# A change to a kernel

A Trainium2 kernel in raw Bass. Each change is traced through the code before it is run; then its result is given, and at the end why.

## The kernel

This version passes the check below. Parts that the changes do not touch are left out, as marked.

~~~python
import concourse.bass as bass
from concourse import mybir
from contextlib import ExitStack, contextmanager
def gps_layer_program(nc, x, src, dst, edge_weight, w_gnn, w_qkv, w_out, gamma, w_router, w_up, w_down,
                      x_out, support_table, edge_table, norm_table):
    f32, i32, u8 = mybir.dt.float32, mybir.dt.int32, mybir.dt.uint8
    ALU, ACT, AX = mybir.AluOpType, mybir.ActivationFunctionType, mybir.AxisListType
    L = 128
    N, D = x.shape
    T = 25
    P = N // T
    E = src.shape[0]
    C = E // P
    DC = D // L
    HEADS, DH = 8, 32
    HPC = L // DH
    XP = w_router.shape[1]
    H = w_up.shape[3] // 2
    HB = H // 2
    HC = -(-H // L)
    HL = H - (HC - 1) * L
    EPS = 1e-05
    SCALE = DH ** -0.5
    ROUND = 1.5 * 2.0 ** 23
    GU = 8
# ... lines 26 to 34 stand in the diff
    ctx = ExitStack()
    with ctx:
        def sb(name, shape, dt=f32):
            return ctx.enter_context(nc.sbuf_tensor(name, shape, dt))
        def sem(name):
            return ctx.enter_context(nc.semaphore(name))
# ... lines 41 to 44 left out
        onehot = norm_all[:, GU * D:GU * (D + P)].rearrange("p (k n) -> p k n", k=GU)
        accf = acc[:, :, :].rearrange("p t d -> p (t d)")
        normf = norm_all[0:P, :]
        ident = sb("ident", [L, L])
        upper = sb("upper", [P, P])
        ones = sb("ones", [P, L])
        lane_row = sb("lane_row", [L, L])
        lane_no = lane_row[:, 0:P]
        chunk_tile = sb("chunk_tile", [1, NCH], i32)
        block_expert = sb("block_expert", [1, NBLK], i32)
        small = sb("small", [L, 960])
        WUP, WDN = XP * DC * 2 * H, XP * HC * D
        arena = sb("arena", [L, WUP + WDN])
        wup = arena[:, 0:WUP]
        wdn = arena[:, WUP:WUP + WDN]
        at = [0]
        def carve(cols, rows=L):
            a = at[0]
            at[0] += cols
            assert at[0] <= WUP + WDN
            return arena[0:rows, a:a + cols]
        src_i, dst_i = carve(C, P).bitcast(i32), carve(C, P).bitcast(i32)
        wgt = carve(C, P)
        tile_of = carve(C, P)
        row_of = carve(C, P)
# ... lines 70 to 79 stand in the diff
        row_in = [carve(D, P), carve(D, P)]
# ... lines 81 to 98 stand in the diff
            wat[0] += cols
            assert wat[0] <= WORK
            return work[:, a:a + cols]
        X = [wcarve(D), wcarve(D)]
        XT = wcarve(DC * L).rearrange("p (c n) -> p c n", c=DC)
        silu = wcarve(H).rearrange("p (a n) -> p a n", a=2)
        G = [wcarve(H), wcarve(H)]
# ... lines 106 to 112 stand in the diff
        so = [0]
        def s_carve(cols, rows=L):
            a = so[0]
            so[0] += cols
            assert so[0] <= 960
            return small[0:rows, a:a + cols]
        tile_no = s_carve(T)
        count = s_carve(T, P)
        first_slot = s_carve(T, P)
        blocks = s_carve(T)
        blocks_to = s_carve(T)
        stats6 = s_carve(6 * T, P)
        stats = stats6.rearrange("p (t s) -> p t s", s=6)
        mean = s_carve(T, P)
        spread = s_carve(T, P)
        rstd = s_carve(T, P)
# ... lines 129 to 131 left out
        kneg = s_carve(DC)
        krec = s_carve(DC)
        wr_sb = s_carve(DC * XP).rearrange("p (c n) -> p c n", c=DC)
        gate = s_carve(2 * T, P).rearrange("p (k t) -> p k t", k=2)
# ... lines 136 to 142 stand in the diff
        block_node = s_carve(NBLK)
        block_empty = s_carve(NBLK)
        TX = T * XP
        rw = work[0:P, 0:7 * TX + 4 * T]
# ... lines 147 to 156 left out
        ps = ctx.enter_context(nc.psum_tensor("ps", [L, 8, 512], f32))
# ... lines 158 to 161 left out
        s_zfill = sem("s_zfill")
        s_recs = sem("s_recs")
        s_support_out = sem("s_support_out")
        s_wup = sem("s_wup")
        s_const = sem("s_const")
        s_pool = sem("s_pool")
        s_dve = sem("s_dve")
        s_act = sem("s_act")
# ... lines 170 to 175 stand in the diff
        std_ready = sem("std_ready")
        xn_ready = sem("xn_ready")
        xnT_psum = sem("xnT_psum")
        xnT_ready = sem("xnT_ready")
        proj_ready = sem("proj_ready")
        proj_free_act = sem("proj_free_act")
# ... lines 182 to 187 left out
        kmaxb_ready = sem("kmaxb_ready")
        kshift_psum = sem("kshift_psum")
        kshift_ready = sem("kshift_ready")
# ... lines 191 to 196 stand in the diff
        q_staged = sem("q_staged")
        qT_psum = sem("qT_psum")
# ... lines 199 to 207 stand in the diff
        chunk_added = sem("chunk_added")
        norm_ready = sem("norm_ready")
        rT_psum = sem("rT_psum")
# ... lines 211 to 214 left out
        expert_map_ready = sem("expert_map_ready")
# ... lines 216 to 235 left out
        def apart(eng):
            eng.sem_inc(s_idle, 1)
        class Steps:
            def __init__(self, eng, s):
                self.eng, self.s, self.n = eng, s, 0
            def mark(self, ins):
                ins.then_inc(self.s, 1)
                self.n = self.n + 1
                return self.n
            def wait(self, but=0):
                self.eng.wait_ge(self.s, self.n - but)
            def link(self, ins):
                self.mark(ins)
                self.wait()
            def link_apart(self, ins):
                self.link(ins)
                apart(self.eng)
            @contextmanager
            def loop(self, start, end, per):
                base = self.n
                with self.eng.Fori(start, end) as i:
                    self.n = base + (i - start) * per
                    yield i
                self.n = base + (end - start) * per
        block = ctx.enter_context(nc.Block())
        support_rows = support_table.rearrange("(p t) d -> p (t d)", t=T)
        edge_rows = edge_table.rearrange("(q c) r -> q (c r)", c=NCH)
# ... lines 263 to 267 left out
        def _(sp):
            sp.dma_start(src_i, src.rearrange("(p c) -> p c", c=C)).then_inc(s_edges, 16)
            sp.dma_start(dst_i, dst.rearrange("(p c) -> p c", c=C)).then_inc(s_edges, 16)
            sp.dma_start(wgt, edge_weight.rearrange("(p c) -> p c", c=C)).then_inc(s_edges, 16)
            sp.dma_start(accf[0:SPLIT], x_rows[0:SPLIT]).then_inc(s_x, 16)
            sp.dma_start(accf[SPLIT:P], x_rows[SPLIT:P]).then_inc(s_x2, 16)
            sp.dma_start(wqkvg[:, :, 0:D], w_gnn.rearrange("(c p) n -> p c n", p=L)).then_inc(s_w, 16)
            wq = w_qkv.rearrange("(c p) n -> p c n", p=L)
            sp.dma_start(wqkvg[:, :, D:2 * D], wq[:, :, 2 * D:3 * D]).then_inc(s_w, 16)
            sp.dma_start(wqkvg[:, :, 2 * D:4 * D], wq[:, :, 0:2 * D]).then_inc(s_w, 16)
            sp.dma_start(wout_sb, w_out.rearrange("(c p) n -> p c n", p=L)).then_inc(s_w, 16)
# ... lines 279 to 301 stand in the diff
            for g in range(T // GB):
                sp.wait_ge(norm_ready, GB * (g + 1))
                cols = slice(g * GB * D, (g + 1) * GB * D)
                sp.dma_start(norm_rows[0:SPLIT, cols], normf[0:SPLIT, cols]).then_inc(norm_out, 16)
                sp.dma_start(norm_rows[SPLIT:P, cols], normf[SPLIT:P, cols]).then_inc(norm_out, 16)
            sp.wait_ge(y_added, 16 * NBLK)
        @block.gpsimd
        def _(pool):
# ... lines 310 to 314 left out
            steps.wait()
# ... lines 316 to 319 left out
            pool.memset(ones[:], 1.0).then_inc(s_const, 1)
# ... lines 321 to 327 left out
                      allow_small_or_imprecise_dtypes=True).then_inc(s_const, 1)
            pool.iota(lane_row[:], [[1, L]], base=0, channel_multiplier=0,
                      allow_small_or_imprecise_dtypes=True).then_inc(s_const, 1)
# ... lines 331 to 362 stand in the diff
                            in_offset=bass.IndirectOffsetOnAxis(ap=stage_gidx[h][:, k % 4:k % 4 + 1], axis=0))\
                            .then_inc(gathered[k], 16)
            def take(j, k):
                steps.link_apart(pool.tensor_copy(stage_token[k][:], block_token[:, bass.ds(j, 1)]))
                pool.indirect_dma_start(
                    out=X[k], out_offset=None, in_=norm_table,
                    in_offset=bass.IndirectOffsetOnAxis(ap=stage_token[k][:], axis=0)).then_inc(x_loaded[k], 16)
            def give(j, k, first):
# ... lines 371 to 374 left out
                pool.indirect_dma_start(
                    out=x_out, out_offset=bass.IndirectOffsetOnAxis(ap=stage_dest[k][:], axis=0),
                    in_=Y[k], in_offset=None, compute_op=ALU.add).then_inc(y_added, 16)
            def turn(j, k, first, more):
# ... lines 379 to 383 left out
            pool.wait_ge(norm_out, 16 * 2 * (T // GB))
# ... lines 385 to 393 left out
            turn(NBLK - 1, 1, False, False)
        @block.scalar
        def _(act):
            steps = Steps(act, s_act)
# ... lines 398 to 406 stand in the diff
            def tile_T(bank):
                return ps[:, bank, 0:DC * P].rearrange("p (c n) -> p c n", c=DC)
            def copy_T(t, k):
                act.wait_ge(xnT_psum, 2 + t + 1)
                copy(row_T[k], tile_T(3 * k)).then_inc(xnT_ready, 1)
            def projections(t, k, more):
                if more:
# ... lines 414 to 420 stand in the diff
            with act.Fori(0, T // 2) as i:
                projections(2 * i, 0, True)
                projections(2 * i + 1, 1, True)
            projections(T - 1, 0, False)
            act.wait_ge(kshift_psum, 1)
            copy(kshift, ps[0:P, 1, 0:D]).then_inc(kshift_ready, 1)
            with act.Fori(0, T) as t:
                act.wait_ge(k_shifted, t + 1)
                act.activation(K[:, bass.ds(t * D, D)], K[:, bass.ds(t * D, D)], ACT.Exp).then_inc(k_exped, 1)
            act.wait_ge(q_ready, T)
            def stage_q(t, k):
                copy(row_in[k], Q[:, bass.ds(t * D, D)]).then_inc(q_staged, 1)
            def mixed(t, k):
                act.wait_ge(mix_psum, t + 1)
                act.activation(K[:, bass.ds(t * D, D)], ps[0:P, 3 * k + 1, 0:D], ACT.Copy).then_inc(mix_copied, 1)
            def attend(t, k, before, more):
# ... lines 437 to 439 left out
                copy(row_T[k], tile_T(3 * k)).then_inc(qT_ready, 1)
# ... lines 441 to 446 left out
                attend(2 * i + 2, 0, True, True)
            attend(T - 2, 1, True, True)
            attend(T - 1, 0, True, False)
# ... lines 450 to 455 stand in the diff
                act.wait_ge(rT_psum, t + 1)
                copy(rxT[:, k, :, :], ps[:, 4 + k, 0:DC * P].rearrange("p (c n) -> p c n", c=DC)).then_inc(rT_ready, 1)
            with act.Fori(0, T // 2) as i:
# ... lines 459 to 463 left out
            def xt_copy(j):
                act.wait_ge(xt_psum, j + 1)
                copy(XT, ps[:, 4, 0:DC * L].rearrange("p (c n) -> p c n", c=DC)).then_inc(xt_ready, 1)
# ... lines 467 to 469 left out
            def gt_copy(j):
                act.wait_ge(gT_psum, j + 1)
                copy(GT[:, 0:4, :], ps[:, 5, :].rearrange("p (c n) -> p c n", n=L)).then_inc(gT_act, 1)
# ... lines 473 to 475 left out
                xt_copy(j + 1)
                gt_copy(j)
            do_silu(NBLK - 1)
# ... lines 479 to 484 stand in the diff
            pe.matmul(ps[:, 3, 32:32 + T], ones[:], count, start=True, stop=True).then_inc(base_ready, 1)
            def transpose_rows(bank, rows):
                for c in range(DC):
                    mm = pe.transpose(ps[:, bank, c * P:(c + 1) * P], rows[:, c * L:(c + 1) * L], ident[0:P, 0:P])
                return mm
            pe.sem_inc(xnT_psum, 2)
# ... lines 491 to 494 left out
            def project(t, k, more):
# ... lines 496 to 498 left out
                pe.wait_ge(proj_free_act, t + 1)
                pe.wait_ge(proj_free_dve, t + 1)
                for n in range(2):
                    for c in range(DC):
                        mm = pe.matmul(ps[0:P, 3 * k + 1 + n, :], row_T[k][:, c, :], wqkvg[:, c, n * 512:(n + 1) * 512],
                                       start=(c == 0), stop=(c == DC - 1))
                mm.then_inc(proj_ready, 1)
# ... lines 506 to 511 left out
            for c in range(DC):
                mm = pe.transpose(ps[:, 0, c * P:(c + 1) * P], kmax[:, c * L:(c + 1) * L], ident[0:P, 0:P])
            mm.then_inc(kmaxT_ready, 1)
            pe.wait_ge(kmaxb_ready, 1)
            for c in range(DC):
                mm = pe.matmul(ps[0:P, 1, c * L:(c + 1) * L], kmaxb[:, c, :], ident[:], start=True, stop=True)
            mm.then_inc(kshift_psum, 1)
# ... lines 519 to 530 stand in the diff
                mm = pe.matmul(ps[:, 1, c * D:(c + 1) * D], ctxT[:, c, :], wout_sb[:, c, :], start=True, stop=True)
            mm.then_inc(mixw_psum, 1)
            pe.wait_ge(mixw_ready, 1)
# ... lines 534 to 536 left out
            def mix(t, k, more):
# ... lines 538 to 540 left out
                for c in range(DC):
                    mm = pe.matmul(ps[0:P, 3 * k + 1, 0:D], row_T[k][:, c, :], mix_w[:, c, :],
                                   start=(c == 0), stop=(c == DC - 1))
                mm.then_inc(mix_psum, 1)
# ... lines 545 to 547 left out
            with pe.Fori(1, T // 2) as i:
                for k in range(2):
                    pe.wait_ge(mix_copied, 2 * i + k - 1)
# ... lines 551 to 556 stand in the diff
                    pe.wait_ge(onehot_ready, i * GU + k + 1)
                    pe.wait_ge(gathered[k], 16 * (i + 1))
                    pe.wait_ge(chunk_added, i * GU + k + 1)
                    pe.matmul(ps[0:P, k % QK, 0:D], onehot[:, k, :], gbuf[:, k, :], start=True, stop=True)\
                        .then_inc(chunk_summed, 1)
            def transpose_x1(t):
                pe.wait_ge(norm_ready, t + 1)
                transpose_rows(4 + t % 2, norm[:, t, :]).then_inc(rT_psum, 1)
            transpose_x1(0)
            for t in range(T):
# ... lines 567 to 569 left out
                for c in range(DC):
                    mm = pe.matmul(ps[0:P, 6, t * XP:(t + 1) * XP], rxT[:, t % 2, c, :], wr_sb[:, c, :],
                                   start=(c == 0), stop=(c == DC - 1))
                mm.then_inc(logits_ready, 1)
# ... lines 574 to 579 stand in the diff
                    mm = pe.matmul(ps[:, 3, 0:2 * NBLK], lane_hot[k][:, t, :],
                                   block_hot[k][:, t, :, :].rearrange("p f j -> p (f j)"),
# ... lines 582 to 588 stand in the diff
                pe.wait_ge(x_loaded[k], 16 * turn)
                for c in range(DC):
                    mm = pe.transpose(ps[:, 4, c * L:(c + 1) * L], X[k][:, c * L:(c + 1) * L], ident[:])
                mm.then_inc(xt_psum, 1)
            def up(j, e):
                pe.wait_ge(xt_ready, j + 1)
                for n in range(4):
                    for c in range(DC):
                        mm = pe.matmul(ps[:, n, 0:HB], XT[:, c, :],
                                       wup[:, bass.ds(e * (DC * 2 * H) + (c * 2 * H + n * HB), HB)],
                                       start=(c == 0), stop=(c == DC - 1))
                mm.then_inc(h_ready, 1)
            def g_transpose(j, k):
                pe.wait_ge(g_ready, j + 1)
                for c in range(HC):
                    w = L if c < HC - 1 else HL
                    mm = pe.transpose(ps[0:w, 5 + c // 4, (c % 4) * L:(c % 4 + 1) * L], G[k][:, c * L:c * L + w], ident[:])
                mm.then_inc(gT_psum, 1)
            def down(j, e):
                pe.wait_ge(gT_act, j + 1)
                pe.wait_ge(gT_dve, j + 1)
                for c in range(HC):
                    w = L if c < HC - 1 else HL
                    mm = pe.matmul(ps[:, 7, 0:D], GT[0:w, c, :], wdn[0:w, bass.ds(e * (HC * D) + c * D, D)],
                                   start=(c == 0), stop=(c == HC - 1))
                mm.then_inc(y_psum, 1)
            def turn(j, k, loads, more):
# ... lines 616 to 634 left out
            pe.wait_ge(y_ready, NBLK - 1)
            down(NBLK - 1, expert(NBLK - 1))
        @block.vector
        def _(dve):
            v = nc.vector
# ... lines 640 to 647 stand in the diff
            dve.wait_ge(s_const, 10)
# ... lines 649 to 663 stand in the diff
                steps.link(v.tensor_scalar(blocks[:, 0:nb], blocks[:, 0:nb], ROUND, -ROUND, ALU.add, ALU.add))
                steps.link(v.tensor_tensor_scan(blocks_to[:, 0:nb], blocks[:, 0:nb], blocks[:, 0:nb], 0.0,
                                                ALU.add, ALU.max))
                steps.link(v.tensor_tensor(first_slot[:, 0:nb], blocks_to[0:P, 0:nb], blocks[0:P, 0:nb], ALU.subtract))
                steps.link(v.scalar_tensor_tensor(first_slot[:, 0:nb], first_slot[:, 0:nb], float(L),
# ... lines 669 to 693 stand in the diff
                return stats6[:, bass.ds(t * 6, 6)]
            def deviation(turn):
                steps.mark(v.tensor_tensor(mean, stats[:, :, 1], stats[:, :, 4], ALU.add))
                steps.mark(v.tensor_tensor(spread, stats[:, :, 1], stats[:, :, 4], ALU.subtract))
                steps.link(v.tensor_tensor(rstd, stats[:, :, 2], stats[:, :, 5], ALU.add))
                steps.mark(v.tensor_scalar(mean, mean, 0.5, None, ALU.mult))
                steps.mark(v.tensor_tensor(spread, spread, spread, ALU.mult))
                steps.link(v.tensor_scalar(rstd, rstd, 1.0 / D, EPS, ALU.mult, ALU.add))
                v.scalar_tensor_tensor(rstd, spread, 0.25, rstd, ALU.mult, ALU.add).then_inc(var_ready, 1)
                dve.wait_ge(std_ready, turn)
# ... lines 704 to 711 stand in the diff
                return a.rearrange("p (h d) -> p h d", h=HEADS)
            def normalise(t, k):
                dve.wait_ge(xnT_psum, t + 1)
                v.tensor_scalar(row_in[k], acc_tile(t), mean[:, bass.ds(t, 1)], rstd[:, bass.ds(t, 1)],
                                ALU.subtract, ALU.mult).then_inc(xn_ready, 1)
            def q_divide(t):
# ... lines 718 to 722 left out
                v.tensor_tensor(qt, qt, qrec.unsqueeze(2).broadcast_to([P, HEADS, DH]), ALU.mult).then_inc(q_ready, 1)
            def use_projections(t, k, before, more):
# ... lines 725 to 727 left out
                q, kk = ps[0:P, 3 * k + 2, 0:D], ps[0:P, 3 * k + 2, D:2 * D]
                steps.mark(v.tensor_reduce(qmax, by_head(q), AX.X, ALU.max))
                steps.link(v.tensor_copy(K[:, bass.ds(t * D, D)], kk))
                v.tensor_tensor(by_head(Q[:, bass.ds(t * D, D)]), by_head(q),
                                qmax.unsqueeze(2).broadcast_to([P, HEADS, DH]), ALU.subtract).then_inc(q_shifted, 1)
                steps.link(v.tensor_tensor(kmax, kk, kmax, ALU.max))
                dve.sem_inc(proj_free_dve, 1)
# ... lines 735 to 744 left out
            dve.sem_inc(kmaxT_ready, 1)
            dve.wait_ge(kmaxT_ready, 2)
            steps.link(v.tensor_reduce(kneg, ps[:, 0, 0:DC * P].rearrange("p (c n) -> p c n", c=DC), AX.X, ALU.max))
            v.tensor_copy(kmaxb, kneg.unsqueeze(2).broadcast_to([L, DC, P])).then_inc(kmaxb_ready, 1)
            dve.wait_ge(kshift_ready, 1)
            with dve.Fori(0, T) as t:
                kt = K[:, bass.ds(t * D, D)]
                v.tensor_tensor(kt, kt, kshift, ALU.subtract).then_inc(k_shifted, 1)
            dve.wait_ge(ctx_ready, 1)
# ... lines 754 to 764 stand in the diff
                steps.mark(v.tensor_scalar(mix_w[:, c, :], ps[:, 1, c * D:(c + 1) * D], krec[:, c:c + 1], None, ALU.mult))
            steps.wait()
            dve.sem_inc(mixw_ready, 1)
            with steps.loop(0, T, 1) as t:
                dve.wait_ge(mix_copied, t + 1)
# ... lines 770 to 803 stand in the diff
                for k in range(GU):
                    dve.wait_ge(chunk_summed, GU + i * GU + k + 1)
                    a = accf[:, bass.ds(tiles[k] * D, D)]
                    v.tensor_tensor(a, a, ps[0:P, k % QK, 0:D], ALU.add).then_inc(chunk_added, 1)
                    if more:
                        edge_rows_of((i + 1) * GU + k, k)
                    dve.wait_ge(chunk_added, QK + i * GU + k + 1)
            for k in range(GU):
                edge_rows_of(k, k)
            with dve.Fori(0, GTURNS - 1) as i:
# ... lines 814 to 826 stand in the diff
                return a.unsqueeze(2).broadcast_to([P, T, XP])
            def over_tiles(a):
                return a.unsqueeze(1).broadcast_to([P, T, XP])
            steps.link(v.tensor_reduce(r1[0], lg, AX.X, ALU.max))
            v.tensor_tensor(probs, lg, over_experts(r1[0]), ALU.subtract).then_inc(var_ready, 1)
# ... lines 832 to 849 left out
            steps.wait()
            steps.link(v.tensor_tensor(both, first, second, ALU.add))
            for e in range(XP):
                steps.mark(v.tensor_tensor_scan(cum[:, :, e], both[:, :, e], both[:, :, e], 0.0, ALU.add, ALU.max))
            steps.wait()
            v.tensor_copy(count[:, 0:XP], cum[:, T - 1, :]).then_inc(pair_count_ready, 1)
            dve.wait_ge(pair_base_ready, 1)
# ... lines 857 to 862 stand in the diff
            for k, mine in enumerate((first, second)):
                steps.link(v.tensor_tensor(key, mine, place, ALU.mult))
                steps.link(v.tensor_reduce(slot, key, AX.X, ALU.add))
                steps.link(v.tensor_scalar(pair_block, slot, 1.0 / L, -0.5 + 0.5 / L, ALU.mult, ALU.add))
# ... lines 867 to 870 left out
                steps.mark(v.tensor_tensor(lane_hot[k], lane_row[0:P].unsqueeze(1).broadcast_to([P, T, L]),
                                           slot.unsqueeze(2).broadcast_to([P, T, L]), ALU.is_equal))
                steps.link(v.tensor_tensor(block_hot[k][:, :, 1, :], block_hot[k][:, :, 0, :],
                                           gate[:, k, :].unsqueeze(2).broadcast_to([P, T, NBLK]), ALU.mult))
# ... lines 875 to 882 stand in the diff
            steps.mark(v.tensor_scalar(block_empty, block_node, 0.0, float(N + 1), ALU.is_lt, ALU.mult))
            steps.link(v.tensor_scalar(block_token, block_node, 0.0, None, ALU.max))
            steps.link(v.tensor_tensor(block_node, block_node, block_empty, ALU.add))
            steps.link(v.tensor_scalar(block_empty, block_empty, 1.0 / (N + 1), lane, ALU.mult, ALU.mult))
            v.tensor_tensor(block_dest, block_node, block_empty, ALU.add).then_inc(blocks_ready, 1)
# ... lines 888 to 901 left out
            def turn(j, k, first):
# ... lines 903 to 914 left out
def kernel(x, src, dst, edge_weight, L0_gnn_W, L0_mix_Wqkv, L0_mix_Wout, L0_mix_gamma,
# ... lines 916 to 920 left out
    L = 128
    N, D = x.shape
    E = src.shape[0]
    XP, H, _ = L0_ffn_w1.shape
    HC = -(-H // L)
    T = 25
    w1, w2, w3 = (np.asarray(a) for a in (L0_ffn_w1, L0_ffn_w2, L0_ffn_w3))
    w_up = np.concatenate([w1, w3], axis=1).transpose(2, 0, 1).reshape(D // L, L, XP, 2 * H).transpose(1, 2, 0, 3)
    w_down = np.zeros((XP, HC * L, D), w2.dtype)
    w_down[:, :H, :] = w2.transpose(0, 2, 1)
    w_down = w_down.reshape(XP, HC, L, D).transpose(2, 0, 1, 3)
# ... lines 932 to 939 left out
    arrays, args = {}, []
    for name, a in ins.items():
        a = np.ascontiguousarray(a)
        arrays[f"in_{name}"] = a
        args.append(nc.dram_tensor(f"in_{name}", a.shape, _mybir.dt.from_np(a.dtype), kind="ExternalInput").ap())
# ... lines 945 to 951 stand in the diff
    return r.results[0]["x_out"][:N]
~~~

## The check

Each version is built for the chip and then run in the instruction-level simulator with its race detector on. The run must end, and the outputs must be finite and agree with the reference within bounds. A version can fail by a data race, a semaphore race, a deadlock, NaN or inf, wrong values, a read of memory that it has not written, or a refusal by the build. The simulator fills memory that was never written with NaN and refuses most reads of bytes that still belong to an earlier tile.

## Change 1, to the kernel above

~~~diff
--- before.py
+++ after.py
@@ -26,9 +26,11 @@
     GTURNS = -(-((E + T * (L - 1)) // L) // GU)
     NCH = GTURNS * GU
     NBLK = (2 * N + XP * (L - 1)) // L
-    SA, SB_ = 9, 8
+    SA, SB_ = 13, 12
     SU = SA + SB_
     STURNS = C // SU
+    SFIRST = 8
+    ROW = 128
     QK = 4
     GB = 5
     assert STURNS * SU == C and P * T == N and P * C == E and T % GB == 0 and T % 2 and NBLK % 2 == 0
@@ -70,10 +72,12 @@
         rank = carve(C, P)
         tmp = carve(C, P)
         tmp2 = carve(C, P)
-        mask = [carve(C // 4 + 1, P).bitcast(u8)[:, 0:C] for _ in range(GB)]
-        zeros = carve(NCH * 3)
-        chunk_no = carve(NCH, 1)
-        chunk_acc = carve(NCH, 1)
+        MW = C // 4 + 1
+        masks = carve(T * MW, P).bitcast(u8)
+        mask = [masks[:, b * 4 * MW:b * 4 * MW + C] for b in range(T)]
+        zeros = carve(NCH * 2)
+        chunk_no = carve(NCH, T)
+        chunk_reached = carve(NCH, T)
         wqkvg = carve(DC * 4 * D).rearrange("p (c n) -> p c n", c=DC)
         wout_sb = carve(DC * D).rearrange("p (c n) -> p c n", c=DC)
         gamma_sb = carve(D, P)
@@ -81,18 +85,22 @@
         row_T = [carve(DC * P).rearrange("p (c n) -> p c n", c=DC) for _ in range(2)]
         Q = carve(T * D, P)
         K = carve(T * D, P)
-        V = carve(T * D, P)
+        V = carve(T * DC * (L + 1), P)
+        V4 = V.rearrange("p (t c n) -> p t c n", c=DC, n=L + 1)
         kmax = carve(D, P)
         kshift = carve(D, P)
         kmaxb = carve(DC * P).rearrange("p (c n) -> p c n", c=DC)
+        context_sb = carve(DC * L).rearrange("p (c n) -> p c n", c=DC)
         ctxT = carve(DC * L).rearrange("p (c n) -> p c n", c=DC)
         mix_w = carve(DC * D).rearrange("p (c n) -> p c n", c=DC)
         WORK = 2 * D + DC * L + 3 * H + HC * L + 2 * D
         work = sb("work", [L, WORK])
-        rec_in = work[:, 0:NCH * 3]
-        gidx = work[:, NCH * 3:NCH * 4].bitcast(i32)
-        rec = work[0:P, NCH * 4:NCH * 4 + 3 * C]
-        slot_i = work[0:P, NCH * 4 + 3 * C:NCH * 4 + 4 * C].bitcast(i32)
+        rec_in = work[:, 0:NCH * 2]
+        gidx = work[:, NCH * 2:NCH * 3].bitcast(i32)
+        edge_row = work[:, NCH * 3:NCH * 4]
+        edge_target = work[:, NCH * 4:NCH * 5]
+        rec = work[0:P, NCH * 5:NCH * 5 + 2 * C]
+        slot_i = work[0:P, NCH * 5 + 2 * C:NCH * 5 + 3 * C].bitcast(i32)
         wat = [0]
         def wcarve(cols):
             a = wat[0]
@@ -106,7 +114,7 @@
         GT = wcarve(HC * L).rearrange("p (c n) -> p c n", c=HC)
         Y = [wcarve(D), wcarve(D)]
         stage_slot = [sb("stage_slot0", [P, SA], i32), sb("stage_slot1", [P, SB_], i32)]
-        stage_rec = [sb("stage_rec0", [P, SA * 3]), sb("stage_rec1", [P, SB_ * 3])]
+        stage_rec = [sb("stage_rec0", [P, SA * 2]), sb("stage_rec1", [P, SB_ * 2])]
         stage_gidx = [sb("stage_gidx0", [L, GU // 2], i32), sb("stage_gidx1", [L, GU // 2], i32)]
         stage_token = [sb("stage_token0", [L, 1], i32), sb("stage_token1", [L, 1], i32)]
         stage_dest = [sb("stage_dest0", [L, 1], i32), sb("stage_dest1", [L, 1], i32)]
@@ -136,7 +144,8 @@
         node_no = s_carve(T, P)
         lane = s_carve(1)
         block_no = s_carve(NBLK, P)
-        block_acc = s_carve(NBLK, 1)
+        block_reached = s_carve(NBLK, XP)
+        small_map = s_carve(2)
         block_token = s_carve(NBLK).bitcast(i32)
         block_dest = s_carve(NBLK).bitcast(i32)
         block_gate = s_carve(NBLK)
@@ -170,6 +179,7 @@
         count_ready = sem("count_ready")
         base_ready = sem("base_ready")
         slots_ready = sem("slots_ready")
+        rec_weights_ready = sem("rec_weights_ready")
         zeros_ready = sem("zeros_ready")
         scattered = [sem("scattered0"), sem("scattered1")]
         var_ready = sem("var_ready")
@@ -191,6 +201,7 @@
         k_shifted = sem("k_shifted")
         k_exped = sem("k_exped")
         ctx_ready = sem("ctx_ready")
+        ctx_masked = sem("ctx_masked")
         ctxT_ready = sem("ctxT_ready")
         mixw_psum = sem("mixw_psum")
         mixw_ready = sem("mixw_ready")
@@ -199,9 +210,10 @@
         qT_ready = sem("qT_ready")
         mix_psum = sem("mix_psum")
         mix_copied = sem("mix_copied")
-        arena_free = sem("arena_free")
         gidx_ready = sem("gidx_ready")
+        gidx_staged = sem("gidx_staged")
         map_ready = sem("map_ready")
+        map_step = sem("map_step")
         gathered = [sem(f"gathered{k}") for k in range(GU)]
         onehot_ready = sem("onehot_ready")
         chunk_summed = sem("chunk_summed")
@@ -279,23 +291,26 @@
             sp.dma_start(wr_sb, w_router.rearrange("(c p) n -> p c n", p=L)).then_inc(s_w, 16)
             sp.dma_start(gamma_sb, gamma).then_inc(s_w, 16)
             sp.wait_ge(zeros_ready, 1)
-            sp.dma_start(edge_rows, zeros[:, 0:NCH * 3]).then_inc(s_zfill, 16)
+            sp.dma_start(edge_rows, zeros[:, 0:NCH * 2]).then_inc(s_zfill, 16)
             sp.dma_start(x_out[N:N + L, :], zeros[:, 0:D]).then_inc(s_zfill, 16)
             sp.wait_ge(support_ready, T)
             sp.dma_start(support_rows[0:SPLIT], normf[0:SPLIT]).then_inc(s_support_out, 16)
             sp.dma_start(support_rows[SPLIT:P], normf[SPLIT:P]).then_inc(s_support_out, 16)
-            sp.wait_ge(arena_free, 1)
-            sp.wait_ge(s_zfill, 32)
-            for e in range(XP):
-                n = DC * 2 * H
-                sp.dma_start(wup[:, e * n:(e + 1) * n], w_up[:, e, :, :].rearrange("p c n -> p (c n)"))\
-                  .then_inc(s_wup, 16)
-                n = HC * D
-                sp.dma_start(wdn[:, e * n:(e + 1) * n], w_down[:, e, :, :].rearrange("p c n -> p (c n)"))\
-                  .then_inc(s_wup, 16)
             sp.wait_ge(scattered[0], 16 * SA * STURNS)
             sp.wait_ge(scattered[1], 16 * SB_ * STURNS)
             sp.dma_start(rec_in, edge_rows).then_inc(s_recs, 16)
+            piece = 0
+            for e in range(XP):
+                for c in range(DC):
+                    n = 2 * H
+                    sp.wait_ge(chunk_added, QK + piece * (NCH // (3 * XP + 1)) + 1)
+                    sp.dma_start(wup[:, (e * DC + c) * n:(e * DC + c + 1) * n], w_up[:, e, c, :]).then_inc(s_wup, 16)
+                    piece += 1
+                n = HC * D
+                sp.wait_ge(chunk_added, QK + piece * (NCH // (3 * XP + 1)) + 1)
+                sp.dma_start(wdn[:, e * n:(e + 1) * n], w_down[:, e, :, :].rearrange("p c n -> p (c n)"))\
+                  .then_inc(s_wup, 16)
+                piece += 1
             sp.wait_ge(x1_ready, 1)
             sp.dma_start(out_rows[0:SPLIT], accf[0:SPLIT]).then_inc(x1_out, 16)
             sp.dma_start(out_rows[SPLIT:P], accf[SPLIT:P]).then_inc(x1_out, 16)
@@ -331,32 +346,36 @@
             pool.iota(expert_rev[:], [[-1, XP]], base=XP, channel_multiplier=0,
                       allow_small_or_imprecise_dtypes=True).then_inc(s_const, 1)
             pool.memset(zeros, 0.0).then_inc(zeros_ready, 1)
-            pool.wait_ge(slots_ready, 2)
+            pool.wait_ge(rec_weights_ready, 1)
+            pool.wait_ge(slots_ready, 1)
             pool.wait_ge(s_zfill, 32)
             def scatter_half(i, h, first):
                 n, at0 = (SA, 0) if h == 0 else (SB_, SA)
                 if not first:
                     pool.wait_ge(scattered[h], 16 * n * i)
                 steps.mark(pool.tensor_copy(stage_slot[h][:], slot_i[:, bass.ds(i * SU + at0, n)]))
-                steps.mark(pool.tensor_copy(stage_rec[h][:], rec[:, bass.ds((i * SU + at0) * 3, n * 3)]))
+                steps.mark(pool.tensor_copy(stage_rec[h][:], rec[:, bass.ds((i * SU + at0) * 2, n * 2)]))
                 steps.wait()
                 apart(pool)
                 for c in range(n):
                     pool.indirect_dma_start(
                         out=edge_table, out_offset=bass.IndirectOffsetOnAxis(ap=stage_slot[h][:, c:c + 1], axis=0),
-                        in_=stage_rec[h][:, 3 * c:3 * c + 3], in_offset=None).then_inc(scattered[h], 16)
+                        in_=stage_rec[h][:, 2 * c:2 * c + 2], in_offset=None).then_inc(scattered[h], 16)
             for h in range(2):
                 scatter_half(0, h, True)
-            with steps.loop(1, STURNS, 4) as i:
+            with steps.loop(1, SFIRST, 4) as i:
                 for h in range(2):
                     scatter_half(i, h, False)
-            pool.wait_ge(gidx_ready, 1)
+            pool.wait_ge(slots_ready, 2)
+            with steps.loop(SFIRST, STURNS, 4) as i:
+                for h in range(2):
+                    scatter_half(i, h, False)
             pool.wait_ge(s_support_out, 32)
-            with steps.loop(0, GTURNS, 2) as i:
+            with pool.Fori(0, GTURNS) as i:
                 for h in range(2):
                     top = GU // 2 * (h + 1)
-                    pool.wait_ge(chunk_summed, i * GU + top)
-                    steps.link_apart(pool.tensor_copy(stage_gidx[h][:], gidx[:, bass.ds(i * GU + GU // 2 * h, GU // 2)]))
+                    pool.wait_ge(gidx_staged, 2 * i + h + 1)
+                    apart(pool)
                     for k in range(GU // 2 * h, top):
                         pool.indirect_dma_start(
                             out=gbuf[:, k, :], out_offset=None, in_=support_table,
@@ -398,9 +417,7 @@
             def copy(out, in_):
                 return act.copy(out, in_)
             act.wait_ge(s_edges, 48)
-            rec3 = rec.rearrange("p (c r) -> p c r", r=3)
-            copy(rec3[:, :, 0], dst_i)
-            copy(rec3[:, :, 2], wgt).then_inc(slots_ready, 1)
+            copy(rec.rearrange("p (c r) -> p c r", r=2)[:, :, 1], wgt).then_inc(rec_weights_ready, 1)
             act.sem_inc(proj_free_act, 2)
             act.wait_ge(var_ready, 1)
             act.activation(rstd, rstd, ACT.Sqrt).then_inc(std_ready, 1)
@@ -414,7 +431,8 @@
                     copy_T(t + 1, 1 - k)
                 act.wait_ge(proj_ready, t + 1)
                 copy(normf[:, bass.ds(t * D, D)], ps[0:P, 3 * k + 1, 0:D]).then_inc(support_ready, 1)
-                copy(V[:, bass.ds(t * D, D)], ps[0:P, 3 * k + 1, D:2 * D]).then_inc(proj_free_act, 1)
+                copy(V4[:, bass.ds(t, 1), :, 0:L], ps[0:P, 3 * k + 1, D:2 * D].rearrange("p (a c n) -> p a c n", a=1, c=DC))\
+                    .then_inc(proj_free_act, 1)
                 act.wait_ge(q_shifted, t + 1)
                 act.activation(Q[:, bass.ds(t * D, D)], Q[:, bass.ds(t * D, D)], ACT.Exp).then_inc(q_exped, 1)
             copy_T(0, 0)
@@ -450,6 +468,12 @@
             mixed(T - 1, 0)
             act.wait_ge(var_ready, 2)
             act.activation(rstd, rstd, ACT.Sqrt).then_inc(std_ready, 1)
+            act.wait_ge(gidx_ready, 1)
+            with act.Fori(0, GTURNS) as i:
+                for h in range(2):
+                    act.wait_ge(chunk_summed, i * GU + GU // 2 * (h + 1))
+                    apart(act)
+                    copy(stage_gidx[h][:], gidx[:, bass.ds(i * GU + GU // 2 * h, GU // 2)]).then_inc(gidx_staged, 1)
             act.wait_ge(var_ready, 3)
             act.activation(rstd, rstd, ACT.Sqrt).then_inc(std_ready, 1)
             def router_copy(t, k):
@@ -479,6 +503,13 @@
             gt_copy(NBLK - 1)
         @block.tensor
         def _(pe):
+            def bucket_map(turn, nb, blocks_n, reached):
+                pe.matmul(ps[0:nb, 6, 0:1], count[:, 0:nb], ones[0:P, 0:1], start=True, stop=True).then_inc(map_step, 1)
+                pe.wait_ge(map_ready, 2 * turn + 1)
+                pe.matmul(ps[0:nb, 7, 0:1], upper[0:nb, 0:nb], small_map[0:nb, 0:1], start=True, stop=True)\
+                  .then_inc(map_step, 1)
+                pe.wait_ge(map_ready, 2 * turn + 2)
+                pe.matmul(ps[0:1, 6, 0:blocks_n], ones[0:nb, 0:1], reached, start=True, stop=True).then_inc(map_step, 1)
             pe.wait_ge(s_const, 10)
             pe.wait_ge(count_ready, 1)
             pe.matmul(ps[0:P, 3, 0:T], upper[:], count, start=True, stop=True)
@@ -519,12 +550,15 @@
             def context(t, start, stop):
                 pe.wait_ge(k_exped, t + 1)
                 for c in range(DC):
-                    kk = K[:, bass.ds(t * D + c * L, L)]
-                    pe.matmul(ps[:, 4 + c, 0:L], V[:, bass.ds(t * D + c * L, L)], kk, start=start, stop=stop)
-                    mm = pe.matmul(ps[:, 6 + c, 0:1], kk, ones[:, 0:1], start=start, stop=stop)
+                    mm = pe.matmul(ps[:, 4 + c, 0:L + 1], K[:, t * D + c * L:t * D + (c + 1) * L],
+                                   V[:, (t * DC + c) * (L + 1):(t * DC + c + 1) * (L + 1)], start=start, stop=stop)
                 return mm
             for t in range(T):
                 mm = context(t, t == 0, t == T - 1)
+            mm.then_inc(ctx_ready, 1)
+            pe.wait_ge(ctx_masked, 1)
+            for c in range(DC):
+                mm = pe.transpose(ps[:, 0, c * L:(c + 1) * L], context_sb[:, c, :], ident[:])
             mm.then_inc(ctx_ready, 1)
             pe.wait_ge(ctxT_ready, 1)
             for c in range(DC):
@@ -551,6 +585,7 @@
                     mix(2 * i + k, k, True)
             pe.wait_ge(mix_copied, T - 2)
             mix(T - 1, 0, False)
+            bucket_map(0, T, NCH, chunk_reached)
             pe.sem_inc(chunk_summed, GU)
             with pe.Fori(0, GTURNS) as i:
                 for k in range(GU):
@@ -574,6 +609,7 @@
             pe.wait_ge(pair_count_ready, 1)
             pe.matmul(ps[0:P, 7, 0:XP], upper[:], count[:, 0:XP], start=True, stop=True)
             pe.matmul(ps[:, 7, 32:32 + XP], ones[:], count[:, 0:XP], start=True, stop=True).then_inc(pair_base_ready, 1)
+            bucket_map(1, XP, NBLK, block_reached)
             for k in range(2):
                 pe.wait_ge(pairs_hot, k + 1)
                 for t in range(T):
@@ -582,7 +618,7 @@
                                    start=(k == 0 and t == 0), stop=(k == 1 and t == T - 1))
             mm.then_inc(pairs_placed, 1)
             pe.wait_ge(expert_map_ready, 1)
-            pe.wait_ge(s_wup, 16 * 2 * XP)
+            pe.wait_ge(s_wup, 16 * 3 * XP)
             def expert(j):
                 return pe.value_load(block_expert[0:1, bass.ds(j, 1)], min_val=0, max_val=XP - 1)
             def x_transpose(j, k, turn):
@@ -640,8 +676,9 @@
             steps = Steps(dve, s_dve)
             v.memset(rank, 0.0).then_inc(s_dve, 1)
             v.memset(kmax, -3.0e38).then_inc(s_dve, 1)
-            v.memset(ctxT, 0.0).then_inc(s_dve, 1)
-            steps.n = 3
+            v.memset(context_sb, 0.0).then_inc(s_dve, 1)
+            v.memset(V4[:, :, :, L], 1.0).then_inc(s_dve, 1)
+            steps.n = 4
             dve.sem_inc(proj_free_dve, 2)
             dve.sem_inc(chunk_added, QK)
             dve.wait_ge(s_edges, 48)
@@ -649,15 +686,26 @@
             steps.link(v.tensor_scalar(tmp, src_i, 1.0 / T, -0.5 + 0.5 / T, ALU.mult, ALU.add))
             steps.link(v.tensor_scalar(row_of, tmp, ROUND, -ROUND, ALU.add, ALU.add))
             steps.link(v.scalar_tensor_tensor(tile_of, row_of, -float(T), src_i, ALU.mult, ALU.add))
-            v.tensor_copy(rec.rearrange("p (c r) -> p c r", r=3)[:, :, 1], row_of).then_inc(s_dve, 1)
-            steps.n += 1
+            steps.mark(v.scalar_tensor_tensor(rec.rearrange("p (c r) -> p c r", r=2)[:, :, 0], dst_i, float(ROW),
+                                              row_of, ALU.mult, ALU.add))
             with steps.loop(0, T // GB, GB) as g:
                 for k in range(GB):
                     b = g * GB + k
-                    steps.mark(v.tensor_scalar(mask[k], tile_of, tile_no[0:P, bass.ds(b, 1)], 0.0, ALU.is_equal,
+                    steps.mark(v.tensor_scalar(masks[:, bass.ds(b * 4 * MW, C)], tile_of, tile_no[0:P, bass.ds(b, 1)], 0.0, ALU.is_equal,
                                                ALU.add, accum_out=count[:, bass.ds(b, 1)]))
                 steps.wait()
             dve.sem_inc(count_ready, 1)
+            def bucket_map(turn, nb, blocks_n, number, reached, out_i):
+                dve.wait_ge(map_step, 3 * turn + 1)
+                m = small_map
+                steps.link(v.tensor_scalar(m[0:nb, 0:1], ps[0:nb, 6, 0:1], 1.0 / L, 0.5 - 0.5 / L, ALU.mult, ALU.add))
+                steps.link(v.tensor_scalar(m[0:nb, 0:1], m[0:nb, 0:1], ROUND, -ROUND, ALU.add, ALU.add))
+                dve.sem_inc(map_ready, 1)
+                dve.wait_ge(map_step, 3 * turn + 2)
+                steps.link(v.tensor_tensor(m[0:nb, 1:2], ps[0:nb, 7, 0:1], m[0:nb, 0:1], ALU.add))
+                v.tensor_scalar(reached, number, m[0:nb, 1:2], None, ALU.is_ge).then_inc(map_ready, 1)
+                dve.wait_ge(map_step, 3 * turn + 3)
+                steps.link(v.tensor_scalar(out_i, ps[0:1, 6, 0:blocks_n], float(nb - 1), None, ALU.min))
             def block_counts(nb, bank):
                 steps.link(v.tensor_scalar(blocks[:, 0:nb], ps[:, bank, 32:32 + nb], 1.0 / L, 0.5 - 0.5 / L,
                                            ALU.mult, ALU.add))
@@ -669,25 +717,28 @@
                                                   ps[0:P, bank, 0:nb], ALU.mult, ALU.add))
             dve.wait_ge(base_ready, 1)
             block_counts(T, 3)
-            with steps.loop(0, T // GB, 3 * GB) as g:
-                for k in range(GB):
-                    steps.mark(v.tensor_scalar(mask[k], tile_of, tile_no[0:P, bass.ds(g * GB + k, 1)], None,
-                                               ALU.is_equal))
+            def slots(c0, c1):
+                cols = slice(c0, c1)
+                for b in range(T + 1):
+                    if b < T:
+                        steps.mark(v.tensor_tensor_scan(ps[0:P, 3 + b % GB, cols], mask[b][:, cols], mask[b][:, cols],
+                                                        first_slot[:, b:b + 1], ALU.add, ALU.max))
+                    if b > 0:
+                        steps.wait(but=1 if b < T else 0)
+                        counted = ps[0:P, 3 + (b - 1) % GB, :]
+                        steps.mark(v.copy_predicated(rank[:, cols], mask[b - 1][:, cols], counted[:, cols]))
+                        if c1 < C:
+                            steps.mark(v.tensor_copy(first_slot[:, b - 1:b], counted[:, c1 - 1:c1]))
                 steps.wait()
-                for k in range(GB + 1):
-                    if k < GB:
-                        steps.mark(v.tensor_tensor_scan(ps[0:P, 3 + k, 0:C], mask[k], mask[k],
-                                                        first_slot[:, bass.ds(g * GB + k, 1)], ALU.add, ALU.max))
-                    if k > 0:
-                        steps.wait(but=1 if k < GB else 0)
-                        apart(dve)
-                        steps.mark(v.copy_predicated(rank, mask[k - 1], ps[0:P, 2 + k, 0:C]))
-                steps.wait()
-            steps.link(v.tensor_scalar(rank, rank, -1.0, None, ALU.add))
-            steps.link(v.tensor_scalar(tmp, rank, 1.0 / L, -0.5 + 0.5 / L, ALU.mult, ALU.add))
-            steps.link(v.tensor_scalar(tmp, tmp, ROUND, -ROUND, ALU.add, ALU.add))
-            steps.link(v.scalar_tensor_tensor(tmp2, tmp, -float(L), rank, ALU.mult, ALU.add))
-            v.scalar_tensor_tensor(slot_i, tmp2, float(NCH), tmp, ALU.mult, ALU.add).then_inc(slots_ready, 1)
+                steps.link(v.tensor_scalar(rank[:, cols], rank[:, cols], -1.0, None, ALU.add))
+                steps.link(v.tensor_scalar(tmp[:, cols], rank[:, cols], 1.0 / L, -0.5 + 0.5 / L, ALU.mult, ALU.add))
+                steps.link(v.tensor_scalar(tmp[:, cols], tmp[:, cols], ROUND, -ROUND, ALU.add, ALU.add))
+                steps.link(v.scalar_tensor_tensor(tmp2[:, cols], tmp[:, cols], -float(L), rank[:, cols],
+                                                  ALU.mult, ALU.add))
+                v.scalar_tensor_tensor(slot_i[:, cols], tmp2[:, cols], float(NCH), tmp[:, cols],
+                                       ALU.mult, ALU.add).then_inc(slots_ready, 1)
+            slots(0, SFIRST * SU)
+            slots(SFIRST * SU, C)
             dve.wait_ge(s_x, 16)
             dve.wait_ge(s_x2, 16)
             def tile_stats(t):
@@ -704,8 +755,9 @@
                 steps.link(v.reciprocal(rstd, rstd))
             def acc_tile(t):
                 return accf[:, bass.ds(t * D, D)]
-            with steps.loop(0, T, 1) as t:
-                steps.mark(v.bn_stats(tile_stats(t), acc_tile(t)))
+            with steps.loop(0, T // GB, GB) as g:
+                for r in range(GB):
+                    steps.mark(v.bn_stats(tile_stats(g * GB + r), acc_tile(g * GB + r)))
             steps.wait()
             deviation(1)
             def by_head(a):
@@ -754,11 +806,13 @@
             for c in range(DC):
                 for h in range(HPC):
                     r = slice(h * DH, (h + 1) * DH)
-                    steps.mark(v.tensor_copy(ctxT[r, c, r], ps[r, 4 + c, r]))
+                    steps.mark(v.tensor_copy(context_sb[r, c, r], ps[r, 4 + c, r]))
             steps.wait()
-            dve.sem_inc(ctxT_ready, 1)
+            dve.sem_inc(ctx_masked, 1)
             for c in range(DC):
-                steps.link(v.reciprocal(krec[:, c:c + 1], ps[:, 6 + c, 0:1]))
+                steps.link(v.reciprocal(krec[:, c:c + 1], ps[:, 4 + c, L:L + 1]))
+            dve.wait_ge(ctx_ready, 2)
+            v.tensor_copy(ctxT, ps[:, 0, 0:DC * L].rearrange("p (c n) -> p c n", c=DC)).then_inc(ctxT_ready, 1)
             steps.link(v.tensor_scalar(krec, krec, SCALE, None, ALU.mult))
             dve.wait_ge(mixw_psum, 1)
             for c in range(DC):
@@ -770,34 +824,29 @@
                 steps.mark(v.bn_stats(tile_stats(t), K[:, bass.ds(t * D, D)]))
             steps.wait()
             deviation(2)
-            with steps.loop(0, T // GB, 3 * GB) as g:
+            with steps.loop(0, T // GB, 2 * GB) as g:
                 rows = [K[:, bass.ds((g * GB + r) * D, D)] for r in range(GB)]
                 for r in range(GB):
                     t = g * GB + r
-                    steps.mark(v.tensor_scalar(rows[r], rows[r], mean[:, bass.ds(t, 1)], rstd[:, bass.ds(t, 1)],
-                                               ALU.subtract, ALU.mult))
+                    steps.mark(v.scalar_tensor_tensor(rows[r], rows[r], mean[:, bass.ds(t, 1)], gamma_sb,
+                                                      ALU.subtract, ALU.mult))
                 steps.wait()
                 for r in range(GB):
-                    steps.mark(v.tensor_tensor(rows[r], rows[r], gamma_sb, ALU.mult))
-                steps.wait()
-                for r in range(GB):
-                    steps.mark(v.tensor_tensor(acc_tile(g * GB + r), acc_tile(g * GB + r), rows[r], ALU.add))
+                    t = g * GB + r
+                    steps.mark(v.scalar_tensor_tensor(acc_tile(t), rows[r], rstd[:, bass.ds(t, 1)], acc_tile(t),
+                                                      ALU.mult, ALU.add))
             steps.wait()
-            def bucket_map(out_i, number, total, nb):
-                steps.link(v.memset(total, 0.0))
-                for b in range(nb - 1):
-                    steps.link(v.scalar_tensor_tensor(total, number, blocks_to[0:1, b:b + 1], total,
-                                                      ALU.is_ge, ALU.add))
-                steps.link(v.tensor_copy(out_i, total))
-            bucket_map(chunk_tile[:], chunk_no, chunk_acc, T)
-            dve.sem_inc(arena_free, 1)
+            bucket_map(0, T, NCH, chunk_no, chunk_reached, chunk_tile[:])
             dve.wait_ge(s_recs, 16)
             dve.wait_ge(s_support_out, 32)
-            rin = rec_in.rearrange("p (c r) -> p c r", r=3)
-            v.tensor_copy(gidx, rin[:, :, 0]).then_inc(gidx_ready, 1)
+            first_number = rec_in.rearrange("p (c r) -> p c r", r=2)[:, :, 0]
+            steps.link(v.tensor_scalar(edge_target, first_number, 1.0 / ROW, -0.5 + 0.5 / ROW, ALU.mult, ALU.add))
+            steps.link(v.tensor_scalar(edge_target, edge_target, ROUND, -ROUND, ALU.add, ALU.add))
+            v.tensor_copy(gidx, edge_target).then_inc(gidx_ready, 1)
+            steps.link(v.scalar_tensor_tensor(edge_row, edge_target, -float(ROW), first_number, ALU.mult, ALU.add))
             def edge_rows_of(c, k):
-                v.tensor_scalar(onehot[:, k, :], lane_no, rec_in[:, bass.ds(c * 3 + 1, 1)],
-                                rec_in[:, bass.ds(c * 3 + 2, 1)], ALU.is_equal, ALU.mult).then_inc(onehot_ready, 1)
+                v.tensor_scalar(onehot[:, k, :], lane_no, edge_row[:, bass.ds(c, 1)],
+                                rec_in[:, bass.ds(c * 2 + 1, 1)], ALU.is_equal, ALU.mult).then_inc(onehot_ready, 1)
             def add_blocks(i, more):
                 _, tiles = nc.values_load_multi_w_load_instructions(
                     chunk_tile[0:1, bass.ds(i * GU, GU)], engines=(mybir.EngineType.DVE,), min_val=0, max_val=T - 1)
@@ -814,13 +863,16 @@
                 add_blocks(i, True)
             add_blocks(GTURNS - 1, False)
             dve.sem_inc(x1_ready, 1)
-            with steps.loop(0, T, 1) as t:
-                steps.mark(v.bn_stats(tile_stats(t), acc_tile(t)))
+            with steps.loop(0, T // GB, GB) as g:
+                for r in range(GB):
+                    steps.mark(v.bn_stats(tile_stats(g * GB + r), acc_tile(g * GB + r)))
             steps.wait()
             deviation(3)
-            with dve.Fori(0, T) as t:
-                v.tensor_scalar(normf[:, bass.ds(t * D, D)], acc_tile(t), mean[:, bass.ds(t, 1)],
-                                rstd[:, bass.ds(t, 1)], ALU.subtract, ALU.mult).then_inc(norm_ready, 1)
+            with dve.Fori(0, T // GB) as g:
+                for r in range(GB):
+                    t = g * GB + r
+                    v.tensor_scalar(normf[:, bass.ds(t * D, D)], acc_tile(t), mean[:, bass.ds(t, 1)],
+                                    rstd[:, bass.ds(t, 1)], ALU.subtract, ALU.mult).then_inc(norm_ready, 1)
             dve.wait_ge(logits_ready, T)
             lg = ps[0:P, 6, 0:TX].rearrange("p (t e) -> p t e", e=XP)
             def over_experts(a):
@@ -857,6 +909,8 @@
             block_counts(XP, 7)
             steps.link(v.tensor_scalar(first_slot[:, 0:XP], first_slot[:, 0:XP], -1.0, None, ALU.add))
             steps.link(v.tensor_tensor(place, cum, over_tiles(first_slot[:, 0:XP]), ALU.add))
+            bucket_map(1, XP, NBLK, block_no[0:XP], block_reached, block_expert[:])
+            dve.sem_inc(expert_map_ready, 1)
             dve.wait_ge(norm_out, 16 * 2 * (T // GB))
             dve.wait_ge(x1_out, 32)
             slot, pair_block = r1[0], r1[1]
@@ -875,8 +929,6 @@
                 steps.link(v.tensor_tensor(block_hot[k][:, :, 0, :], block_hot[k][:, :, 0, :],
                                            node_no.unsqueeze(2).broadcast_to([P, T, NBLK]), ALU.mult))
                 dve.sem_inc(pairs_hot, 1)
-            bucket_map(block_expert[:], block_no[0:1], block_acc, XP)
-            dve.sem_inc(expert_map_ready, 1)
             dve.wait_ge(pairs_placed, 1)
             steps.mark(v.tensor_copy(block_gate, ps[:, 3, NBLK:2 * NBLK]))
             steps.link(v.tensor_scalar(block_node, ps[:, 3, 0:NBLK], -1.0, None, ALU.add))
@@ -945,7 +997,7 @@
     args.append(nc.dram_tensor("x_out", (N + L, D), f32, kind="ExternalOutput").ap())
     chunks = -(-((E + T * (L - 1)) // L) // 8) * 8
     args.append(nc.dram_tensor("support_table", (N, D), f32, kind="Internal").ap())
-    args.append(nc.dram_tensor("edge_table", (L * chunks, 3), f32, kind="Internal").ap())
+    args.append(nc.dram_tensor("edge_table", (L * chunks, 2), f32, kind="Internal").ap())
     args.append(nc.dram_tensor("norm_table", (N, D), f32, kind="Internal").ap())
     gps_layer_program(nc, *args)
     r = _run(nc, [arrays], core_ids=[0])
~~~

### Trace

1. Hunks in order.
 - Constants: `SA, SB_ = 13, 12`, `SFIRST = 8`, `ROW = 128`.
 - Arena: 25 masks, two-column `zeros`, `chunk_no`/`chunk_reached` on T rows, V with a ones column, `context_sb`.
 - `work`: two-column records, `edge_row`, `edge_target`.
 - small: `block_reached`, `small_map`. New semaphores: `rec_weights_ready`, `ctx_masked`, `gidx_staged`, `map_step`. `arena_free` is gone.
 - SP: expert weights move after the record load, in pieces. Pool: scatter in two spans, gathers follow `gidx_staged`. ACT: V4 copy, index staging.
 - PE: `bucket_map`, merged context matmul, transpose into bank 0.
 - DVE: packed record number, split `slots`, reordered gamma/rstd, unrolled loops, new `bucket_map`.
 - Host: `edge_table` is two wide.

2. Sizes. A scan over C columns fits one 512-column bank, and C was divisible by 17 and must now be by 25. So C = 425 and STURNS = 17. P ≤ 128 gives E ≤ 54400, hence NCH ≤ 456. `rec`/`slot_i` end at 5·NCH+3C, against 4·NCH+4C before: NCH−C more columns, at most 31. H and XP are not printed, so neither the arena nor the `work` total can be formed. Small grows by two columns.

3. Packed number. `dst_i*128 + row_of` is below 3200·128 = 409600, exact in fp32. Decoding rounds d + r/128 − 0.49609; r = 0 gives d−0.496 and r = 127 gives d+0.496, so both round to d. `edge_row` is number − 128·d, exact. An unfilled record is 0 with weight 0, hence node 0, row 0 and no contribution.

4. Record writers. DVE writes column 0 and ACT column 1. Pool waits `rec_weights_ready` 1 and `slots_ready` 1. Is column 0 complete by then? It is marked on `s_dve`, and `steps.wait()` in the mask loop covers it long before `slots_ready`. Initial marks are rank, kmax, context_sb and the V4 ones: four, matching `steps.n = 4`.

5. `slots(0,200)`.
 - b=0: scan into bank 3.
 - b=1: scan into bank 4, `wait(but=1)` leaves only that scan open, `copy_predicated` reads bank 3, and `first_slot[:,0]` takes counted column 199.
 - b=5: the scan reuses bank 3. Its last readers were at b=1, covered by the wait at b=2.
 - b=25: `but=0`, bank 7.
 - The closing `steps.wait()` completes all `first_slot` copies before `slots(200,425)` reads them as initial state. Each column's scan continues from its running count, so ranks equal the unsplit ones. Each `rank` update waits for the previous one.
 - The removed `apart(dve)` only incremented `s_idle`; no printed line waits on it, and the thresholds here are plain integers.

6. Scatter. Turns 0 to 7 read columns 0..199, and `slots_ready` 2 gates 200..424. DVE meanwhile writes only `slot_i[:,200:]`. Half 0 waits 16·13·i before rewriting its staging. SP's total is 16·13·17 = 3536, which Pool produces. Marks are four per trip in both loops.

7. V4. The ACT copy has shape [P,1,2,128] on both sides; tile t starts at 258t. PE reads `(t*DC+c)*129` for 129 columns, the last being the ones written by DVE. Ordering is DVE marks, `k_shifted`, `k_exped`, PE. The output is KᵀV plus the K sum in column 128, one group per bank (4, 5), so no `first_mm` clears another group.

8. Context. DVE copies the 32×32 diagonal blocks from banks 4 and 5 into the zeroed `context_sb`, then `ctx_masked`. PE transposes into bank 0 while DVE takes reciprocals from banks 4 and 5: no shared bank. `ctx_ready` 2 gates the copy to `ctxT`, and `ctxT_ready` gates the matmul. Two transposes restore the [v,k] layout the product with `wout_sb` needs. Bank 0's earlier reader, `kneg`, finished before `kmaxb_ready`.

9. `bucket_map(0)`.
 - PE: column totals into bank 6, `map_step` 1. DVE: ceil(total/128), `map_ready` 1. PE: `upper` product into bank 7, `map_step` 2.
 - Is `upper` exclusive? It also yields `first_slot`, from which ranks start with a later −1, so it must be. Adding own blocks gives the inclusive limit.
 - DVE writes `reached`, `map_ready` 2. PE sums over 25 rows into bank 6, one bank since NCH ≤ 456, `map_step` 3. `min 24` equals the old sum that omitted the last bucket.
 - `count` is still the edge count. The iota of `chunk_no` is left out; the verdict does not guess at it.

10. `bucket_map(1)`. Its first matmul overwrites the logits in bank 6. Are they still being read? `pair_count_ready` follows a `steps.wait()` after the DVE work, so `lg` is finished. DVE may be reading bank 7 in `block_counts` at that moment, a different bank. PE writes bank 7 only after `map_ready` 3, issued after the linked `block_counts`. Thresholds are steps 4, 5, 6 and ready 3, 4. DVE reaches this before `pairs_hot`, as PE does, so no cycle. No other printed line increments `map_ready`.

11. Gather staging. PE adds GU = 8 to `chunk_summed`.
 - Turn 0: ACT waits 4, then 8; Pool waits `gidx_staged` 1, then 2.
 - Turn 1, half 0: ACT waits 12, meaning chunks 0..3 are summed. PE had waited `gathered[k]`, so the DMAs reading `stage_gidx[0]` are over and `gbuf` is free.
 - The last turn follows the same rule. Indices below 3200 pass ScalarE's fp32 exactly. ACT reaches `var_ready` 3 only after this loop, and DVE issues it only after all chunks.

12. Weight pieces over the arena. Piece 0 waits `chunk_added` 5, the first real addition.
 - DVE by then is past K, gamma, `chunk_no` and masks. PE is past `chunk_reached` via `map_step` 3. ACT's K writes are covered by `mix_copied`.
 - The zero-fill reads `zeros`, and SP no longer waits `s_zfill` here. Pool waits 32 before scattering and SP waits both `scattered` totals, which closes it.
 - `edge_row`, `gidx` and `rec_in` are in `work`, `onehot` in `norm_all`, outside the arena.
 - The last threshold, 4+(3XP−1)·(NCH//(3XP+1))+1, stays under 4+NCH. PE expects 16·3·XP: two up pieces and one down piece per expert. `(e*DC+c)*n` matches PE's offsets.

13. Remaining arithmetic. (K−mean)·gamma, then ·rstd + acc, is the same product with 10 marks per trip, matching `2 * GB`. A wait separates the two passes. The unrolled `bn_stats` loops mark five per trip; `norm_ready` still reaches 25.

14. No fault is found on the printed lines. The riskiest new access is the weight DMA into the arena during edge aggregation; `sp.wait_ge(chunk_added, QK + piece * ... + 1)` closes it, with `scattered` covering the zero-fill. Remaining risk is the arena and `work` totals, which cannot be formed, and the hidden lines. The forecast is a pass.

Verdict before the run: it passes the check (chance of passing: 80 in 100).

### Result

The version passed the check.

## Why change 1 passed

A near version failed with a semaphore race:

~~~text
SemaphoreRace: DVE (I-2569) increments semaphore 114:slots_ready from 2 to 3 and is not ordered after Pool (I-158)'s wait for it >= 2, which can be met by Activation (I-703) (incremented it to 1) and also by this update: on hardware the wait may pass after either.
~~~

From that version to this one:

~~~diff
--- before.py
+++ after.py
@@ -180,4 +180,5 @@
         base_ready = sem("base_ready")
         slots_ready = sem("slots_ready")
+        rec_weights_ready = sem("rec_weights_ready")
         zeros_ready = sem("zeros_ready")
         scattered = [sem("scattered0"), sem("scattered1")]
@@ -346,5 +347,6 @@
                       allow_small_or_imprecise_dtypes=True).then_inc(s_const, 1)
             pool.memset(zeros, 0.0).then_inc(zeros_ready, 1)
-            pool.wait_ge(slots_ready, 2)
+            pool.wait_ge(rec_weights_ready, 1)
+            pool.wait_ge(slots_ready, 1)
             pool.wait_ge(s_zfill, 32)
             def scatter_half(i, h, first):
@@ -365,5 +367,5 @@
                 for h in range(2):
                     scatter_half(i, h, False)
-            pool.wait_ge(slots_ready, 3)
+            pool.wait_ge(slots_ready, 2)
             with steps.loop(SFIRST, STURNS, 4) as i:
                 for h in range(2):
@@ -416,5 +418,5 @@
                 return act.copy(out, in_)
             act.wait_ge(s_edges, 48)
-            copy(rec.rearrange("p (c r) -> p c r", r=2)[:, :, 1], wgt).then_inc(slots_ready, 1)
+            copy(rec.rearrange("p (c r) -> p c r", r=2)[:, :, 1], wgt).then_inc(rec_weights_ready, 1)
             act.sem_inc(proj_free_act, 2)
             act.wait_ge(var_ready, 1)
~~~

The weak place is Pool's start of the scatter. It stages `rec` and `slot_i`, which have two writers: ACT copies the weights, and DVE writes the packed number and, in two calls of `slots`, the slot indices.

In the near version ACT's copy and both `slots` calls incremented `slots_ready`, and Pool waited for 2, then 3. The message says that Pool's wait for 2 can be met by Activation's increment to 1 "and also by this update", DVE's from 2 to 3. Nothing orders DVE's second increment after that wait. So a count of 2 could mean ACT plus the first slots, or both slot spans without ACT's weights.

Here the copy of `wgt` ends in `.then_inc(rec_weights_ready, 1)`, and Pool has `pool.wait_ge(rec_weights_ready, 1)` followed by `pool.wait_ge(slots_ready, 1)`. The printed increments of `slots_ready` now all come from DVE, in order. Value 1 means columns 0 to 199, and value 2, awaited before the second loop, means columns 200 to 424. DVE may run ahead to 2 before Pool's first wait without changing what that wait promises.

The deciding rule comes from the message: a later increment not ordered after a wait must not be one that could stand in for another that the wait needs.

On a chip. No chip run of this version is shown, and a pass in the simulator leaves that open.

The trace in hindsight. The forecast was right. Steps 4 and 6 decided it for the place where the near version broke: the waits `rec_weights_ready` 1, `slots_ready` 1 and later 2, with their columns. Neither step asked which engines increment `slots_ready`, so the separation of the two writers was used but never argued. Recounted: 8·25 = 200, 16·13·17 = 3536, 25 masks ending in bank 7, NCH at most 456. Step 2 left the arena and `work` totals open and step 9 left the `chunk_no` iota open, both on values or lines that are not printed; the passed build settles that the space suffices, and the passed check that the outputs built on the map agree with the reference.

To carry over. When one engine's single increment on a shared semaphore is split into several, check each wait for every set of increments from all engines that could meet it; a second producer needs its own semaphore unless every increment that a wait does not count is ordered after that wait or after the increments that it counts, or could not stand in for one that the wait needs.
